# Decoder-layer kernel: two PSUM banks for the last output-projection tiles, three-way split of the expert hidden tile, early Exp table load, later final-norm factors

A Trainium2 kernel in raw Bass, reviewed for correctness before it was run.

## The reference

~~~python
import numpy as np
import jax
import jax.numpy as jnp
def _softmax(x, axis=-1):
    return jax.nn.softmax(x, axis=axis)
def _gelu(x):
    return jax.nn.gelu(x, approximate=True)
def _silu(x):
    return jax.nn.silu(x)
def _sigmoid(x):
    return jax.nn.sigmoid(x)
def _layernorm(x, axis=-1, eps=1e-05):
    m = jnp.mean(x, axis=axis, keepdims=True)
    v = jnp.var(x, axis=axis, keepdims=True)
    return (x - m) / jnp.sqrt(v + eps)
def _scatter_add(tgt, idx, src, axis=0):
    return tgt.at[idx].add(src)
def _segment_sum(src, seg, n):
    return jax.ops.segment_sum(src, seg, n)
kernel_name = 'mk_decoder_postln_d1_seqx_r8_180b69'
def setup_inputs(seed: int=0):
    np.random.seed(seed)
    _w = jnp.asarray
    def _rec_inputs():
        import jax
        import jax.numpy as jnp
        _rk = jax.random.key(seed)
        x = -0.000125 + 0.9999 * jax.random.normal(jax.random.fold_in(_rk, 1), (4, 256, 256), jnp.float32)
        _lenS = 256 - jax.random.randint(jax.random.fold_in(_rk, 7), (4,), 0, max(1, 256 // 4) + 1, jnp.int32)
        _lenS2 = 256 - jax.random.randint(jax.random.fold_in(_rk, 8), (4,), 0, max(1, 256 // 4) + 1, jnp.int32)
        _ctx_2048P = jax.random.normal(jax.random.fold_in(_rk, 11), (4, 16, 256), jnp.float32)
        _ctx_2048c = jax.random.dirichlet(jax.random.fold_in(_rk, 511), 0.3 * jnp.ones((16,), jnp.float32), (4, 256))
        _ctx_2048t = jnp.einsum('bsk,bkd->bsd', _ctx_2048c, _ctx_2048P)
        _ctx_2048t = _ctx_2048t * jax.lax.rsqrt(jnp.mean(jnp.square(_ctx_2048t)) + 1e-12) * 0.953939
        ctx_2048 = 1.72703e-05 + 1.00003 * (_ctx_2048t + 0.3 * jax.random.normal(jax.random.fold_in(_rk, 611), (4, 256, 256), jnp.float32))
        return (x, ctx_2048)
    x, ctx_2048 = _rec_inputs()
    def _L0_attn_setup():
        import jax, jax.numpy as jnp
        import numpy as np
        key = jax.random.key(seed)
        ks = jax.random.split(key, 5)
        B, S, D = (1, 512, 256)
        H, Dh = (16, 128)
        scale = 1.0 / np.sqrt(D).astype(np.float32)
        return {'x': jax.random.normal(ks[0], (B, S, D), dtype=jnp.float32), 'W_K': jax.random.normal(ks[1], (H, Dh, D), dtype=jnp.float32) * scale, 'W_Q': jax.random.normal(ks[2], (H, Dh, D), dtype=jnp.float32) * scale, 'W_V': jax.random.normal(ks[3], (H, Dh, D), dtype=jnp.float32) * scale, 'W_O': jax.random.normal(ks[4], (D, H * Dh), dtype=jnp.float32) * scale}
    _L0_attn_all = _L0_attn_setup()
    _L0_attn_in = {k: v for k, v in _L0_attn_all.items() if k in ('W_K', 'W_Q', 'W_V', 'W_O')}
    del _L0_attn_all
    def _L0_xattn_setup():
        import jax, jax.numpy as jnp
        import numpy as np
        DIM = 256
        NH = 16
        HD = DIM // NH
        EPS = 1e-06
        IMG_LEN = 257
        def rms_norm(x, w, eps=EPS):
            xf = x.astype(jnp.float32)
            y = xf * jax.lax.rsqrt(jnp.mean(xf * xf, axis=-1, keepdims=True) + eps)
            return y.astype(x.dtype) * w
        def linear(x, w, b):
            return jnp.einsum('blc,oc->blo', x, w) + b
        def attention(q, k, v):
            scale = 1.0 / jnp.sqrt(jnp.asarray(HD, q.dtype))
            scores = jnp.einsum('bqhd,bkhd->bhqk', q, k) * scale
            probs = jax.nn.softmax(scores, axis=-1)
            return jnp.einsum('bhqk,bkhd->bqhd', probs, v)
        key = jax.random.key(seed)
        ks = jax.random.split(key, 12)
        B, L = (2, 1024)
        s = 0.02
        inp = {'x': jax.random.normal(ks[0], (B, L, DIM), jnp.float32), 'context': jax.random.normal(ks[1], (B, 769, DIM), jnp.float32), 'q_w': jax.random.normal(ks[2], (DIM, DIM), jnp.float32) * s, 'q_b': jnp.zeros((DIM,), jnp.float32), 'k_w': jax.random.normal(ks[3], (DIM, DIM), jnp.float32) * s, 'k_b': jnp.zeros((DIM,), jnp.float32), 'v_w': jax.random.normal(ks[4], (DIM, DIM), jnp.float32) * s, 'v_b': jnp.zeros((DIM,), jnp.float32), 'k_img_w': jax.random.normal(ks[5], (DIM, DIM), jnp.float32) * s, 'k_img_b': jnp.zeros((DIM,), jnp.float32), 'v_img_w': jax.random.normal(ks[6], (DIM, DIM), jnp.float32) * s, 'v_img_b': jnp.zeros((DIM,), jnp.float32), 'o_w': jax.random.normal(ks[7], (DIM, DIM), jnp.float32) * s, 'o_b': jnp.zeros((DIM,), jnp.float32), 'norm_q_w': jnp.ones((DIM,), jnp.float32), 'norm_k_w': jnp.ones((DIM,), jnp.float32), 'norm_k_img_w': jnp.ones((DIM,), jnp.float32)}
        return inp
    _L0_xattn_all = _L0_xattn_setup()
    _L0_xattn_in = {k: v for k, v in _L0_xattn_all.items() if k in ('q_w', 'q_b', 'k_w', 'k_b', 'v_w', 'v_b', 'k_img_w', 'k_img_b', 'v_img_w', 'v_img_b', 'o_w', 'o_b', 'norm_q_w', 'norm_k_w', 'norm_k_img_w')}
    del _L0_xattn_all
    def _L0_ffn_setup():
        import jax, jax.numpy as jnp
        import numpy as np
        B, S, D, F, E, K = (2, 256, 256, 1024, 8, 2)
        key = jax.random.key(seed)
        k0, k1, k2, k3 = jax.random.split(key, 4)
        scale = lambda k, shape, fan_in: jax.random.normal(k, shape, jnp.float32) * fan_in ** (-0.5)
        return {'inputs': jax.random.normal(k0, (B, S, D), jnp.float32), 'gate_w': scale(k1, (D, E), D), 'gate_b': jnp.zeros((E,), jnp.float32), 'w1': scale(k2, (E, D, F), D), 'b1': jnp.zeros((E, F), jnp.float32), 'w2': scale(k3, (E, F, D), F), 'b2': jnp.zeros((E, D), jnp.float32)}
    _L0_ffn_all = _L0_ffn_setup()
    _L0_ffn_in = {k: v for k, v in _L0_ffn_all.items() if k in ('gate_w', 'gate_b', 'w1', 'b1', 'w2', 'b2')}
    del _L0_ffn_all
    return {'x': x, 'ctx_2048': ctx_2048, 'L0_attn_W_K': _L0_attn_in['W_K'], 'L0_attn_W_Q': _L0_attn_in['W_Q'], 'L0_attn_W_V': _L0_attn_in['W_V'], 'L0_attn_W_O': _L0_attn_in['W_O'], 'L0_xattn_q_w': _L0_xattn_in['q_w'], 'L0_xattn_q_b': _L0_xattn_in['q_b'], 'L0_xattn_k_w': _L0_xattn_in['k_w'], 'L0_xattn_k_b': _L0_xattn_in['k_b'], 'L0_xattn_v_w': _L0_xattn_in['v_w'], 'L0_xattn_v_b': _L0_xattn_in['v_b'], 'L0_xattn_k_img_w': _L0_xattn_in['k_img_w'], 'L0_xattn_k_img_b': _L0_xattn_in['k_img_b'], 'L0_xattn_v_img_w': _L0_xattn_in['v_img_w'], 'L0_xattn_v_img_b': _L0_xattn_in['v_img_b'], 'L0_xattn_o_w': _L0_xattn_in['o_w'], 'L0_xattn_o_b': _L0_xattn_in['o_b'], 'L0_xattn_norm_q_w': _L0_xattn_in['norm_q_w'], 'L0_xattn_norm_k_w': _L0_xattn_in['norm_k_w'], 'L0_xattn_norm_k_img_w': _L0_xattn_in['norm_k_img_w'], 'L0_ffn_gate_w': _L0_ffn_in['gate_w'], 'L0_ffn_gate_b': _L0_ffn_in['gate_b'], 'L0_ffn_w1': _L0_ffn_in['w1'], 'L0_ffn_b1': _L0_ffn_in['b1'], 'L0_ffn_w2': _L0_ffn_in['w2'], 'L0_ffn_b2': _L0_ffn_in['b2']}
def reference(x, ctx_2048, L0_attn_W_K, L0_attn_W_Q, L0_attn_W_V, L0_attn_W_O, L0_xattn_q_w, L0_xattn_q_b, L0_xattn_k_w, L0_xattn_k_b, L0_xattn_v_w, L0_xattn_v_b, L0_xattn_k_img_w, L0_xattn_k_img_b, L0_xattn_v_img_w, L0_xattn_v_img_b, L0_xattn_o_w, L0_xattn_o_b, L0_xattn_norm_q_w, L0_xattn_norm_k_w, L0_xattn_norm_k_img_w, L0_ffn_gate_w, L0_ffn_gate_b, L0_ffn_w1, L0_ffn_b1, L0_ffn_w2, L0_ffn_b2):
    import jax
    import jax.numpy as jnp
    def _L0_attn_ref(x, W_K, W_Q, W_V, W_O):
        import jax, jax.numpy as jnp
        import numpy as np
        b, pos, d_model = x.shape
        d_head = W_K.shape[1]
        k = jnp.einsum('ihd,bpd->biph', W_K, x)
        q = jnp.einsum('ihd,bpd->biph', W_Q, x)
        v = jnp.einsum('ihd,bpd->biph', W_V, x)
        scores = jnp.einsum('biph,biqh->biqp', k, q)
        mask = jnp.tril(jnp.ones((pos, pos), dtype=x.dtype))
        masked = scores * mask - jnp.float32(10000000000.0) * (1.0 - mask)
        attn = jax.nn.softmax(masked / jnp.sqrt(jnp.float32(d_head)), axis=-1)
        z = jnp.einsum('biqp,biph->biqh', attn, v)
        z_flat = jnp.transpose(z, (0, 2, 1, 3)).reshape(b, pos, -1)
        out = jnp.einsum('df,bqf->bqd', W_O, z_flat)
        return out
    def _L0_xattn_ref(x, context, q_w, q_b, k_w, k_b, v_w, v_b, k_img_w, k_img_b, v_img_w, v_img_b, o_w, o_b, norm_q_w, norm_k_w, norm_k_img_w):
        import jax, jax.numpy as jnp
        import numpy as np
        DIM = 256
        NH = 16
        HD = DIM // NH
        EPS = 1e-06
        IMG_LEN = 257
        def rms_norm(x, w, eps=EPS):
            xf = x.astype(jnp.float32)
            y = xf * jax.lax.rsqrt(jnp.mean(xf * xf, axis=-1, keepdims=True) + eps)
            return y.astype(x.dtype) * w
        def linear(x, w, b):
            return jnp.einsum('blc,oc->blo', x, w) + b
        def attention(q, k, v):
            scale = 1.0 / jnp.sqrt(jnp.asarray(HD, q.dtype))
            scores = jnp.einsum('bqhd,bkhd->bhqk', q, k) * scale
            probs = jax.nn.softmax(scores, axis=-1)
            return jnp.einsum('bhqk,bkhd->bqhd', probs, v)
        B, L, _ = x.shape
        ctx_img = context[:, :IMG_LEN]
        ctx_txt = context[:, IMG_LEN:]
        q = rms_norm(linear(x, q_w, q_b), norm_q_w).reshape(B, L, NH, HD)
        k = rms_norm(linear(ctx_txt, k_w, k_b), norm_k_w).reshape(B, -1, NH, HD)
        v = linear(ctx_txt, v_w, v_b).reshape(B, -1, NH, HD)
        k_img = rms_norm(linear(ctx_img, k_img_w, k_img_b), norm_k_img_w).reshape(B, -1, NH, HD)
        v_img = linear(ctx_img, v_img_w, v_img_b).reshape(B, -1, NH, HD)
        img_x = attention(q, k_img, v_img)
        txt_x = attention(q, k, v)
        out = (txt_x + img_x).reshape(B, L, DIM)
        return linear(out, o_w, o_b)
    def _L0_ffn_ref(inputs, gate_w, gate_b, w1, b1, w2, b2):
        import jax, jax.numpy as jnp
        import numpy as np
        B, S, D, F, E, K = (2, 256, 256, 1024, 8, 2)
        x = inputs.reshape(-1, inputs.shape[-1])
        n = x.shape[0]
        gate_probs = jax.nn.softmax(x @ gate_w + gate_b, axis=-1)
        weights, selected = jax.lax.top_k(gate_probs, K)
        weights = weights / jnp.sum(weights, axis=-1, keepdims=True)
        comb = jnp.zeros((n, E), x.dtype).at[jnp.arange(n)[:, None], selected].set(weights)
        h = jax.nn.gelu(jnp.einsum('nd,edf->enf', x, w1) + b1[:, None, :])
        expert_out = jnp.einsum('enf,efd->end', h, w2) + b2[:, None, :]
        out = jnp.einsum('ne,end->nd', comb, expert_out)
        return out.reshape(inputs.shape[:-1] + (out.shape[-1],))
    x = _layernorm(x + _L0_attn_ref(x, L0_attn_W_K, L0_attn_W_Q, L0_attn_W_V, L0_attn_W_O), axis=-1)
    x = _layernorm(x + _L0_xattn_ref(x, ctx_2048, L0_xattn_q_w, L0_xattn_q_b, L0_xattn_k_w, L0_xattn_k_b, L0_xattn_v_w, L0_xattn_v_b, L0_xattn_k_img_w, L0_xattn_k_img_b, L0_xattn_v_img_w, L0_xattn_v_img_b, L0_xattn_o_w, L0_xattn_o_b, L0_xattn_norm_q_w, L0_xattn_norm_k_w, L0_xattn_norm_k_img_w), axis=-1)
    x = _layernorm(x + _L0_ffn_ref(x, L0_ffn_gate_w, L0_ffn_gate_b, L0_ffn_w1, L0_ffn_b1, L0_ffn_w2, L0_ffn_b2), axis=-1)
    return x
_drawn_inputs = setup_inputs
def setup_inputs(seed=0):
    import zlib
    import numpy as np
    out = dict(_drawn_inputs(seed))
    spreads = {'L0_xattn_q_b': (0.0, 0.312),
     'L0_xattn_k_b': (0.0, 0.1),
     'L0_xattn_v_b': (0.0, 0.1),
     'L0_xattn_k_img_b': (0.0, 0.61),
     'L0_xattn_v_img_b': (0.0, 0.1),
     'L0_xattn_o_b': (0.0, 0.1),
     'L0_xattn_norm_q_w': (1.0, 0.6),
     'L0_xattn_norm_k_w': (1.0, 0.2),
     'L0_xattn_norm_k_img_w': (1.0, 0.6),
     'L0_ffn_gate_b': (0.0, 0.1),
     'L0_ffn_b1': (0.0, 0.1),
     'L0_ffn_b2': (0.0, 0.1)}
    factors = {}
    for name, (base, spread) in spreads.items():
        noise = np.random.default_rng([zlib.crc32(name.encode()), seed]).standard_normal(out[name].shape)
        drawn = base * np.exp(spread * noise) if base else spread * noise
        out[name] = jnp.asarray(drawn.astype(out[name].dtype))
    for name, factor in factors.items():
        out[name] = (out[name] * factor).astype(out[name].dtype)
    return out
~~~

## The kernel before

This version passed the check below.

Parts that the change does not touch are left out, as marked.

~~~python
import concourse.bass as bass
from concourse import mybir
from contextlib import ExitStack
def build_decoder_layer(nc, xT_d, x_d, w_attn_d, ctxT_d, w_x_d, qb_d, kb_d, vb_d, ob_d, nq_d, nk_d,
                        gate_w_d, gate_b_d, w1_d, b1_d, w2_d, b2_d, xs_d, ys_d, out_d):
    f32 = mybir.dt.float32
    f32r = mybir.dt.float32r
    bf16 = mybir.dt.bfloat16
    u32 = mybir.dt.uint32
    i32 = mybir.dt.int32
    ALU = mybir.AluOpType
    ACT = mybir.ActivationFunctionType
    AX = mybir.AxisListType
    P = 128
    D = 256
    DC = D // P
    B = x_d.shape[1] // 2
    TT = x_d.shape[1]
    N = TT * P
    S = N // B
    PAIRS = w_attn_d.shape[0]
    H = 2 * PAIRS
    DH = P
    STEPS = H * B
    XH = 16
    XD = D // XH
    ITEMS = XH * B
    E = w1_d.shape[0]
    F = w1_d.shape[3]
    FC = F // P
    SCALE = float(DH) ** -0.5
    XSCALE = float(XD) ** -0.5
    MASKED = 1e10 * SCALE
    LN_EPS = 1e-5
    RMS_EPS = 1e-6
    PART = 512
    BIG = 3.0e38
    RSQRT_SEED = 1597463007.0
    AWAY = 4.0 * E * N
    CAP = N
    ctx = ExitStack()
    with ctx:
        def sem(name):
            return ctx.enter_context(nc.semaphore(name))
        def sb(stack, name, shape, dt=f32):
            return stack.enter_context(nc.sbuf_tensor(name, shape, dt))
        acc = sb(ctx, "acc", [P, TT, D])
        ident = sb(ctx, "ident", [P, P])
        stats = sb(ctx, "stats", [P, TT, 6])
        mv = sb(ctx, "mv", [P, TT, 2])
        rstd = sb(ctx, "rstd", [P, TT])
        shift = sb(ctx, "shift", [P, TT])
        nt_a = sb(ctx, "nt_a", [P, TT])
        nt_b = sb(ctx, "nt_b", [P, TT])
        nt_c = sb(ctx, "nt_c", [P, TT])
        eps_ln = sb(ctx, "eps_ln", [P, 1])
        eps_rms = sb(ctx, "eps_rms", [P, 1])
        kss = sb(ctx, "kss", [P, TT])
        qss = sb(ctx, "qss", [P, TT])
        krs = sb(ctx, "krs", [P, TT])
        qrs = sb(ctx, "qrs", [P, TT])
        ctxT = sb(ctx, "ctxT", [P, DC, N])
        w_x = sb(ctx, "w_x", [P, 4, DC, D])
        rows_bc = sb(ctx, "rows_bc", [P, 5, D])
        vb_col = sb(ctx, "vb_col", [P, DC])
# ... lines 66 to 106 left out
        QT = [sb(s1, f"QT{i}", [P, N]) for i in range(2)]
        KT = [sb(s1, f"KT{i}", [P, N]) for i in range(2)]
        V = sb(s1, "V", [P, TT, 2 * DH])
        Sm = [sb(s1, f"Sm{i}", [P, 384]) for i in range(2)]
        Pr = [sb(s1, f"Pr{i}", [P, 384]) for i in range(2)]
        PT = [sb(s1, f"PT{i}", [P, 384]) for i in range(2)]
# ... lines 113 to 120 left out
        QA = [sb(s2, f"QA{i}", [P, XH // 2, S], f32r) for i in range(2)]
        QB = [sb(s2, f"QB{i}", [P, XH // 2, S], f32r) for i in range(2)]
# ... lines 123 to 130 left out
        XK = [XK0, XK1]
# ... lines 132 to 154 left out
        bank = [ctx.enter_context(nc.psum_tensor(f"bank{i}", [P, 512], f32)) for i in range(8)]
        ps_qk = bank[0:2]
        ps_s = bank[2:4]
        ps_t = bank[4]
        ps_v = bank[5]
        ps_o = bank[6]
        ps_z = bank[7]
        ps_stack = bank[0:2]
        ps_xt = bank[6:8]
        names = """x_in0 x_in1 acc_in wqk_in0 wqk_in1 wv_in wo_in misc_in
            x0_written slots_zeroed
            zeroed ident_ready mask_ready x_split wqk_hi_ready wqk_split wv_hi_ready wv_split wo_hi_ready wo_split
            qk_done qk_evac v_done v_evac s_done s_masked exp_done rinv_ready p_norm pt_done pt_evac
            pv_done zhi_ready zlo_ready o_done o_added chain
            x1_ready xt_done xt_evac
            xk_done xv_done k_ready k_ss v_ready q_done q_ready q_ss
            pool_step krs_ready stats_ready rstd_ready weights_ready stack_ready stk_done stk_evac_act stk_evac_dve qzero_ready vzero_ready vd_ready
            xs_done xmax_ready xexp_done xrinv_ready xp_norm xpt_done xpt_evac xpv_done xz_evac
            xo_done xbias_ready xo_added
            x2_ready x2t_done x2t_evac g_in g_done sub_ready gexp_done sel_ready rank_done rank_read slots_ready cum_ready
            xs_written w_in0 w_in1 b2_in xg_in xgt_done xgt_ready h_done h_gelu h_hi_ready h_split w2_hi_ready w2_split y_done y_evac y_stored
            ylo_in yhi_in0 yhi_in1 yhi_in2 yhi_in3 yhi_in4 yhi_in5 yhi_in6 yhi_in7 var_ready root_ready factors_ready out_ready out_written""".split()
        s = {n: sem(n) for n in names}
        block = ctx.enter_context(nc.Block())
        def pairs_loop(eng, body):
            body(0, first_pair=True)
            with eng.Fori(1, PAIRS - 1) as p:
                body(p)
            body(PAIRS - 1, last_pair=True)
        ROUNDS = [(0, TT - 2), (TT - 2, TT)]
        H_PARTS = (0, 5)
        STACK_AT = (6, 7, 8, 9, 11, 12, 13, 14)
        def stack_parts(u, normed):
            k = u // 2 % 2
            parts = stack[u % 2][:, :, :]
            if k == 1:
                hi = parts[:, :, 0:2 * XD].rearrange("p h (a d) -> p h a d", a=2)
                lo = parts[:, :, 2 * XD:4 * XD].rearrange("p h (a d) -> p h a d", a=2)
            else:
                four = parts.rearrange("p h (a c d) -> p h a c d", a=2, c=2)
                hi, lo = four[:, :, :, 0, :], four[:, :, :, 1, :]
            whole = normed[:, :].rearrange("p (h d) -> p h d", h=XH).unsqueeze(2).to_broadcast([P, XH, 2, XD])
            return hi, lo, whole
        @block.sync
        def _(sp):
# ... lines 200 to 205 left out
            sp.dma_start(w_raw[:, 3, :], w_attn_d[0, :, 3, :]).then_inc(s["wo_in"], 16)
            sp.dma_start(acc[:, :, :], x_d).then_inc(s["acc_in"], 16)
            sp.wait_ge(s["wqk_split"], 1)
            sp.dma_start(w_raw[:, 0, :], w_attn_d[1, :, 0, :]).then_inc(s["wqk_in0"], 16)
# ... lines 210 to 222 left out
            def next_parts(p):
# ... lines 224 to 234 left out
                sp.dma_start(w_raw[:, 1, :], w_attn_d[bass.ds(p + 2, 1), :, 1, :]).then_inc(s["wqk_in1"], 16)
            with sp.Fori(0, PAIRS - 2) as p:
                next_parts(p)
            sp.wait_ge(s["wo_split"], PAIRS - 1)
            sp.dma_start(w_raw[:, 3, :], w_attn_d[PAIRS - 1, :, 3, :]).then_inc(s["wo_in"], 16)
            for d, e in [(xs_d, e) for e in range(PAIRS - 2, E)] + [(ys_d, e) for e in range(PAIRS - 1, E)]:
                sp.dma_start(d[e * N:(e + 1) * N, :].rearrange("(a b) d -> a (b d)", a=P),
                             w1[0][:, :, :].rearrange("p c f -> p (c f)")).then_inc(s["slots_zeroed"], 16)
# ... lines 243 to 260 left out
                lo = hi
            sp.wait_ge(s["xgt_done"], lo + 1)
            sp.dma_start(xg[:, :], xs_d[0:P, :]).then_inc(s["xg_in"], 16)
            for t in range(TT):
                sp.wait_ge(s["out_ready"], t + 1)
                sp.dma_start(out_d[:, t, :], acc[:, t, :]).then_inc(s["out_written"], 16)
            sp.wait_ge(s["out_written"], 16 * TT)
        @block.gpsimd
        def _(pool):
            g = nc.gpsimd
            pool.sem_inc(s["xgt_done"], 1)
            pool.sem_inc(s["h_gelu"], FC)
            pool.sem_inc(s["h_split"], 2)
            pool.sem_inc(s["y_done"], 1)
            pool.sem_inc(s["y_evac"], 1)
            g.memset(ident[:, :], 0.0).then_inc(s["zeroed"], 1)
            g.memset(mask[:, :], 0.0).then_inc(s["zeroed"], 1)
            g.memset(before[:, :], 0.0).then_inc(s["zeroed"], 1)
            pool.wait_ge(s["zeroed"], 3)
            g.affine_select(out=ident[:, :], in_=ident[:, :], compare_op=ALU.not_equal, fill=1.0,
                            base=0, pattern=[[-1, P]], channel_multiplier=1).then_inc(s["ident_ready"], 1)
            for at in (0, 256):
                g.affine_select(out=mask[:, at:at + P], in_=mask[:, at:at + P], compare_op=ALU.is_ge,
                                fill=MASKED, base=0, pattern=[[-1, P]],
                                channel_multiplier=1).then_inc(s["mask_ready"], 1)
            g.affine_select(out=before[:, :], in_=before[:, :], compare_op=ALU.is_ge, fill=1.0,
                            base=0, pattern=[[-1, P]], channel_multiplier=1).then_inc(s["ident_ready"], 1)
            g.memset(ones_bf[:, :], 1.0).then_inc(s["ident_ready"], 1)
# ... lines 289 to 303 left out
            def split_wo(p, first_pair=False):
                pool.wait_ge(s["wo_in"], 16 * p + 16)
                if not first_pair:
                    pool.wait_ge(s["o_done"], TT * p)
                split(3, wo_hi, wo_lo, s["wo_hi_ready"], p + 1, s["wo_split"])
# ... lines 309 to 325 left out
            pool.wait_ge(s["qk_done"], 4 * H)
            pool.wait_ge(s["v_done"], TT * PAIRS)
            pool.wait_ge(s["wo_split"], PAIRS)
            for i in range(2):
                g.memset(QA[i][:, :, :].bitcast(f32), 0.0).then_inc(s["qzero_ready"], 1)
# ... lines 331 to 365 left out
            stack_make(1)
            pool.wait_ge(s["o_added"], STEPS)
            for i in range(2):
                g.memset(Vd[i][:, :, :, :], 0.0).then_inc(s["vzero_ready"], 1)
# ... lines 370 to 388 left out
            for t in range(TT):
                g.tensor_tensor(acc[:, t, :], acc[:, t, :], rows_bc[:, 2, :], ALU.add).then_inc(s["xbias_ready"], 1)
            q_scale(4, TT)
            for b in range(2, B):
# ... lines 393 to 398 left out
            rsqrt(rstd, mv[:, 0:TT - 2, 1], 1.0, LN_EPS, 0, TT - 2)
            pool.sem_inc(s["rstd_ready"], 1)
            pool.wait_ge(s["slots_zeroed"], 16 * (2 * E - 1))
            for r, (t0, t1) in enumerate(ROUNDS):
                pool.wait_ge(s["slots_ready"], r + 1)
                for t in range(t0, t1):
                    for k in range(2):
                        g.indirect_dma_start(xs_d, bass.IndirectOffsetOnAxis(ap=slot_i[:, t, k:k + 1], axis=0),
                                             acc[:, t, :], None).then_inc(s["xs_written"], 16)
            pool.wait_ge(s["cum_ready"], 1)
            lo = 0
# ... lines 410 to 417 left out
                            .then_inc(s["ylo_in"], 16)
                with pool.Fori(lo, hi) as i:
                    pool.wait_ge(s["y_evac"], i + 2)
                    row = nc.s_assert_within((i - lo) * P + e * CAP, e * CAP, (e + 1) * CAP - P,
                                             skip_runtime_bounds_check_because="an expert has at most CAP tokens")
                    g.dma_start(ys_d[bass.ds(row, P), :], ys[:, :]).then_inc(s["y_stored"], 16)
                lo = hi
            pool.wait_ge(s["y_stored"], lo * 16 + 16)
            pool.nop(nofuse=True)
            for t in range(TT):
                g.indirect_dma_start(y_hi[:, t, :], None, ys_d,
                                     bass.IndirectOffsetOnAxis(ap=slot_i[:, t, 1:2], axis=0)).then_inc(s[f"yhi_in{t}"], 16)
        def stack_reads(n):
            batch, m = n // 8, n % 8
            return (6 * batch + (m // 2 + 1 if m < 4 else m - 1), 6 * batch + ((m + 1) // 2 if m < 4 else m - 1))
        @block.tensor
        def _(pe):
            mm = nc.tensor.matmul
            def three(out, lh, ll, rh, rl, start, stop):
                mm(out, lh, rh, start=start, stop=False)
                mm(out, lh, rl, start=False, stop=False)
                return mm(out, ll, rh, start=False, stop=stop)
            def qk_unit(p, hh, u, fill=False):
                n = 8 * p + 4 * hh + u
                if u == 0:
                    pe.wait_ge(s["wqk_split"], 2 * p + hh + 1)
                if not (fill and u < 2):
                    pe.wait_ge(s["qk_evac"], n - 1)
                cols = slice(u // 2 * 512, u // 2 * 512 + 512)
                for c in range(DC):
                    a = u % 2 * 256 + c * P
                    last = three(ps_qk[u % 2][:, :], wqk_hi[hh][:, a:a + P], wqk_lo[hh][:, a:a + P],
                                 xT_hi[:, c, cols], xT_lo[:, c, cols], c == 0, c == DC - 1)
                last.then_inc(s["qk_done"], 1)
            def v_unit(p, t, fill=False):
                if t == 0:
                    pe.wait_ge(s["wv_split"], p + 1)
                if not (fill and t == 0):
                    pe.wait_ge(s["v_evac"], TT * p + t)
                for c in range(DC):
                    last = three(ps_v[:, 0:D], xT_hi[:, c, t * P:(t + 1) * P], xT_lo[:, c, t * P:(t + 1) * P],
                                 wv_hi[:, c * 256:(c + 1) * 256], wv_lo[:, c * 256:(c + 1) * 256],
                                 c == 0, c == DC - 1)
                last.then_inc(s["v_done"], 1)
            def scores(p, st, first_pair):
                hh, b = st // B, st % B
                pe.wait_ge(s["qk_evac"], 8 * p + 4 * hh + 2 * (b // 2) + 2)
                if not (first_pair and st < 2):
                    pe.wait_ge(s["s_masked"], 8 * p + st - 1)
                ps, q_, k_ = ps_s[st % 2], QT[hh], KT[hh]
                at = b * S
                mm(ps[:, 0:P], q_[:, at:at + P], k_[:, at:at + P], start=True, stop=True)
                mm(ps[:, P:P + S], q_[:, at + P:at + S], k_[:, at:at + S], start=True, stop=True)\
                    .then_inc(s["s_done"], 1)
            def transposes(i, buf, fill=False):
                pe.wait_ge(s["p_norm"], i + 1)
                if not fill:
                    pe.wait_ge(s["pt_evac"], i)
                for k in range(3):
                    last = nc.tensor.transpose(ps_t[:, k * P:(k + 1) * P], Pr[buf][:, k * P:(k + 1) * P], ident[:, :])
                last.then_inc(s["pt_done"], 1)
            def pv(p, st, fill=False):
                hh, b = st // B, st % B
                i = 8 * p + st
                pe.wait_ge(s["v_evac"], TT * p + 2 * b + 2)
                pe.wait_ge(s["pt_evac"], i + 1)
                if not fill:
                    pe.wait_ge(s["zlo_ready"], i)
                mm(ps_z[:, 0:S], V[:, 2 * b, hh * DH:(hh + 1) * DH], PT[st % 2][:, 0:S], start=True, stop=False)
                mm(ps_z[:, P:S], V[:, 2 * b + 1, hh * DH:(hh + 1) * DH], PT[st % 2][:, S:S + P],
                   start=False, stop=True).then_inc(s["pv_done"], 1)
            def o_unit(p, t, fill=False):
                if t == 0:
                    pe.wait_ge(s["wo_split"], p + 1)
                pe.wait_ge(s["zlo_ready"], 8 * p + 5 + t // 2)
                if not fill:
                    pe.wait_ge(s["o_added"], TT * p + t)
                for hh in range(2):
                    last = three(ps_o[:, 0:D], z_hi[:, hh, t * P:(t + 1) * P], z_lo[:, hh, t * P:(t + 1) * P],
                                 wo_hi[:, hh * D:(hh + 1) * D], wo_lo[:, hh * D:(hh + 1) * D], hh == 0, hh == 1)
                last.then_inc(s["o_done"], 1)
            def xk_unit(t):
                pe.wait_ge(s["misc_in"], 16 * 8)
                pe.wait_ge(s["v_evac"], TT * PAIRS)
                if t >= 1:
                    pe.wait_ge(s["k_ready"], t)
                for c in range(DC):
                    last = mm(ps_v[:, 0:D], ctxT[:, c, t * P:(t + 1) * P], w_x[:, 1, c, :],
                              start=c == 0, stop=c == DC - 1)
                last.then_inc(s["xk_done"], 1)
            def xv_unit(t):
# ... lines 509 to 515 left out
            def attend(p, first_pair=False, last_pair=False):
                for st in range(8):
                    hh = st // B
                    prev_p, prev = (p, st - 1) if st else (p - 1, 7)
                    started = st > 0 or not first_pair
                    v_tiles = [(p, 4 + 2 * st), (p, 5 + 2 * st)] if st < 2 else \
                        [(p + 1, 2 * (st - 6)), (p + 1, 2 * (st - 6) + 1)] if st >= 6 and not last_pair else []
                    o_tiles = [(p - 1, 2 + 2 * st), (p - 1, 3 + 2 * st)] if st < 3 and not first_pair else \
                        [(p, 0), (p, 1)] if st == 7 else []
                    if v_tiles:
                        v_unit(*v_tiles[0])
# ... lines 527 to 529 left out
                    if o_tiles:
                        o_unit(*o_tiles[0], fill=first_pair and st == 7)
                    if started:
                        transposes(8 * p + st - 1, (st - 1) % 2, fill=first_pair and st == 1)
                    if hh == 0:
                        qk_unit(p, 1, st)
                    elif not last_pair:
# ... lines 537 to 613 left out
            def x_pv(j):
# ... lines 615 to 619 left out
                if h % 8 == 0:
                    if g < 2:
                        pe.wait_ge(s["q_ready"], 4 if g == 0 else TT)
                    else:
                        pe.wait_ge(s["xz_evac"], g - 1)
# ... lines 625 to 725 left out
            for e in range(E):
# ... lines 727 to 729 left out
                with pe.Fori(lo, hi) as i:
                    pe.wait_ge(s["xgt_ready"], i + 1)
                    for f in range(FC):
                        pe.wait_ge(s["h_gelu"], i * FC + f + FC - 3)
                        for c in range(DC):
                            last = mm(bank[f % 4][:, 0:P], w1e[:, c, f * P:(f + 1) * P], xgT[:, c, :],
                                      start=c == 0, stop=c == DC - 1)
                        last.then_inc(s["h_done"], 1)
                    xg_transposes(i * 16 + 32)
                    pe.wait_ge(s["y_evac"], i + 1)
                    pe.wait_ge(s["w2_split"], e + 1)
                    for f in range(FC):
                        if f in H_PARTS:
                            pe.wait_ge(s["h_split"], i * 2 + 3 + H_PARTS.index(f))
                        last = three(bank[5][:, 0:D], hT_hi[:, f, :], hT_lo[:, f, :], w2_hi[e % 2][:, f, :],
                                     w2_lo[:, f, :], f == 0, f == FC - 1)
                    last.then_inc(s["y_done"], 1)
                lo = hi
        @block.scalar
        def _(act):
            A = nc.scalar.activation
            def qk_evac(p, hh, u):
                act.wait_ge(s["qk_done"], 8 * p + 4 * hh + u + 1)
                dst = (QT if u % 2 == 0 else KT)[hh][:, u // 2 * 512:u // 2 * 512 + 512]
                A(dst, ps_qk[u % 2][:, :], ACT.Copy, scale=1.0 if u % 2 == 0 else -SCALE).then_inc(s["qk_evac"], 1)
            def v_evac(p, t):
                act.wait_ge(s["v_done"], TT * p + t + 1)
                A(V[:, t, :], ps_v[:, 0:D], ACT.Copy).then_inc(s["v_evac"], 1)
            def z_high(p, st):
                hh, b = st // B, st % B
                act.wait_ge(s["pv_done"], 8 * p + st + 1)
                A(z_hi[:, hh, b * S:(b + 1) * S], ps_z[:, 0:S], ACT.Copy).then_inc(s["zhi_ready"], 1)
            def exps(p, st, first_pair):
                buf = st % 2
                act.wait_ge(s["s_masked"], 8 * p + st + 1)
                if not (first_pair and st < 2):
                    act.wait_ge(s["pt_done"], 8 * p + st - 1)
                A(Pr[buf][:, 0:P], Sm[buf][:, 0:P], ACT.Exp, bias=nmax[buf][:, 0:1], scale=-1.0,
                  accum_out=rsum[buf][:, 0:1])
                A(Pr[buf][:, P:384], Sm[buf][:, P:384], ACT.Exp, bias=nmax[buf][:, 1:2], scale=-1.0,
                  accum_out=rsum[buf][:, 1:2]).then_inc(s["exp_done"], 1)
            def k_squares(t):
                act.wait_ge(s["k_ready"], t + 1)
                if t >= 1:
                    act.wait_ge(s["k_ss"], t)
# ... lines 775 to 778 left out
            def evacuate(p, first_pair=False, last_pair=False):
                for st in range(8):
                    v_tiles = [(p, 4 + 2 * st), (p, 5 + 2 * st)] if st < 2 else \
                        [(p + 1, 2 * (st - 6)), (p + 1, 2 * (st - 6) + 1)] if st >= 6 and not last_pair else []
                    if st >= 2 or not first_pair:
# ... lines 784 to 852 left out
            def gate_exp():
                act.wait_ge(s["sub_ready"], 1)
                A(probs[:, :, :], logits[:, :, :], ACT.Exp).then_inc(s["gexp_done"], 1)
            def norm_root(count, a, z):
                act.wait_ge(s["var_ready"], count)
                A(rstd[:, a:z], mv[:, a:z, 1], ACT.Sqrt, bias=eps_ln[:, 0:1]).then_inc(s["root_ready"], 1)
            z_high(PAIRS - 1, 7)
            act.wait_ge(s["k_ss"], TT)
            A(krs[:, :], kss[:, :], ACT.Sqrt, scale=1.0 / D, bias=eps_rms[:, 0:1]).then_inc(s["root_ready"], 1)
            stack_read(0)
            norm_root(1, 0, TT // 2)
            stack_read(2)
            norm_root(2, TT // 2, TT)
            act.wait_ge(s["misc_in"], 16 * 8)
            for t in range(TT):
                xt_evac(t)
                if t == 2:
                    q_squares(0)
                    q_squares(1)
                    act.wait_ge(s["q_ss"], 2)
                    A(qrs[:, 0:2], qss[:, 0:2], ACT.Sqrt, scale=1.0 / D, bias=eps_rms[:, 0:1])\
                        .then_inc(s["root_ready"], 1)
            for n in range(4, 8):
                stack_read(n)
            for j in range(ITEMS):
                b, h = j // XH, j % XH
                if j >= 2:
                    xpt_evac(j - 2)
                x_exps(j)
                if b == 0 and h in (1, 3, 5, 7):
                    if h == 1:
                        q_squares(2)
                        q_squares(3)
                    q_squares(4 + h // 2)
                if b + 1 < B and h - 1 in STACK_AT:
                    stack_read(8 * (b + 1) + STACK_AT.index(h - 1))
                if b == B - 1:
                    if h in (10, 11):
# ... lines 891 to 909 left out
            lo = 0
            for e in range(E):
                hi = act.value_load(cum_i[0:1, e:e + 1], min_val=1, max_val=3 * E)
                if 1 <= e < E - 1:
                    act.wait_ge(s["y_done"], lo + 1)
                    d = s[f"w_in{(e + 1) % 2}"]
                    act.dma_start(w1[(e + 1) % 2][:, :, :], w1_d[e + 1]).then_inc(d, 16)
                    act.dma_start(w2[(e + 1) % 2][:, :, :], w2_d[e + 1]).then_inc(d, 16)
                with act.Fori(lo, hi) as i:
                    for f in range(FC):
                        act.wait_ge(s["h_done"], i * FC + f + 1)
                        if f in H_PARTS:
                            act.wait_ge(s["h_split"], i * 2 + 1 + H_PARTS.index(f))
                        A(hT[:, f, :], bank[f % 4][:, 0:P], ACT.Gelu_apprx_tanh, bias=b1[:, e, f:f + 1])\
                            .then_inc(s["h_gelu"], 1)
                if e + 1 < E:
                    w2_high(e + 1)
                lo = hi
            for g in range(TT // 2):
                norm_root(4 + g, 2 * g, 2 * g + 2)
                act.wait_ge(s["factors_ready"], g + 1)
                for t in (2 * g, 2 * g + 1):
                    A(acc[:, t, :], acc[:, t, :], ACT.Identity, scale=rstd[:, t:t + 1], bias=shift[:, t:t + 1])\
                        .then_inc(s["out_ready"], 1)
        @block.vector
        def _(dve):
# ... lines 936 to 941 left out
            def inverse(dst, count):
                dve.wait_ge(s["root_ready"], count)
                return v.reciprocal(dst, dst)
            def split_x(half):
                cols = slice(half * 512, (half + 1) * 512)
# ... lines 947 to 954 left out
            def mask_max(p, st, first_pair):
                buf = st % 2
                dve.wait_ge(s["s_done"], 8 * p + st + 1)
                if not (first_pair and st < 2):
                    dve.wait_ge(s["exp_done"], 8 * p + st - 1)
                dve.nop(nofuse=True)
                for a, z in ((0, P), (P, 384)):
                    last = v.tensor_tensor_reduce(out=Sm[buf][:, a:z], in0=ps_s[buf][:, a:z], in1=mask[:, a:z],
                                                  scale=1.0, scalar=BIG, op0=ALU.add, op1=ALU.min,
                                                  accum_out=nmax[buf][:, (a > 0):(a > 0) + 1])
                last.then_inc(s["s_masked"], 1)
            def pt_evac(i, buf, fill=False):
                dve.wait_ge(s["pt_done"], i + 1)
                if not fill:
                    dve.wait_ge(s["pv_done"], i - 1)
                v.tensor_copy(PT[buf][:, :], ps_t[:, 0:384]).then_inc(s["pt_evac"], 1)
            def o_add(p, t, start=False):
                m = TT * p + t
                dve.wait_ge(s["o_done"], m + 1)
                if not start:
                    dve.wait_ge(s["o_added"], m)
                v.tensor_tensor(acc[:, t, :], acc[:, t, :], ps_o[:, 0:D], ALU.add).then_inc(s["o_added"], 1)
            def z_low(p, st):
                hh, b = st // B, st % B
                dve.wait_ge(s["zhi_ready"], 8 * p + st + 1)
                cols = slice(b * S, (b + 1) * S)
                v.tensor_tensor(z_lo[:, hh, cols], ps_z[:, 0:S], z_hi[:, hh, cols].bitcast(f32), ALU.subtract)\
                    .then_inc(s["zlo_ready"], 1)
            def normalise(i, buf):
                dve.wait_ge(s["exp_done"], i + 1)
                v.reciprocal(rinv[buf][:, :], rsum[buf][:, :]).then_inc(s["rinv_ready"], 1)
                dve.wait_ge(s["rinv_ready"], i + 1)
                v.tensor_scalar(Pr[buf][:, 0:P], Pr[buf][:, 0:P], rinv[buf][:, 0:1], None, ALU.mult)
                v.tensor_scalar(Pr[buf][:, P:384], Pr[buf][:, P:384], rinv[buf][:, 1:2], None, ALU.mult)\
                    .then_inc(s["p_norm"], 1)
            def k_add(t):
                dve.wait_ge(s["xk_done"], t + 1)
                if t == 0:
                    dve.wait_ge(s["misc_in"], 16 * 8)
                v.tensor_tensor(k_tok[:, t, :], ps_v[:, 0:D], rows_bc[:, 1, :], ALU.add).then_inc(s["k_ready"], 1)
            def soften(p, first_pair=False, last_pair=False):
                for st in range(8):
                    o_tiles = [(p - 1, 2 + 2 * st), (p - 1, 3 + 2 * st)] if st < 3 and not first_pair else \
                        [(p, 0), (p, 1)] if st == 7 else []
                    if 1 <= st < 4 and not first_pair:
                        o_add(p - 1, 1 + 2 * st)
                    if st == 0 and not first_pair:
                        o_add(p - 1, 1)
                    if st >= 2 or not first_pair:
                        z_low(*((p, st - 2) if st >= 2 else (p - 1, st + 6)))
                    if last_pair and 2 <= st < 6:
                        k_add(2 * (st - 2))
                    mask_max(p, st, first_pair)
                    if o_tiles:
                        o_add(*o_tiles[0], start=first_pair)
                    if st > 0 or not first_pair:
                        pt_evac(8 * p + st - 1, (st - 1) % 2, fill=first_pair and st < 3)
                    normalise(8 * p + st, st % 2)
                    if last_pair and 2 <= st < 6:
# ... lines 1014 to 1053 left out
            def q_add(t):
                dve.wait_ge(s["q_done"], t + 1)
                ps = bank[4 + t % 2] if t < 4 else bank[5]
                v.tensor_tensor(q_tok[:, t, :], ps[:, 0:D], rows_bc[:, 0, :], ALU.add).then_inc(s["q_ready"], 1)
            def x_max(j):
                dve.wait_ge(s["xs_done"], j + 1)
# ... lines 1060 to 1069 left out
            def xo_add(t, stats_sem="chain"):
                dve.wait_ge(s["xo_done"], t + 1)
                dve.wait_ge(s["xbias_ready"], TT)
                v.tensor_tensor(acc[:, t, :], acc[:, t, :], ps_stack[t % 2][:, 0:D], ALU.add).then_inc(s["xo_added"], 1)
                dve.wait_ge(s["xo_added"], t + 1)
                if stats_sem == "chain":
# ... lines 1076 to 1169 left out
            stack_read(1)
            dve.wait_ge(s["o_added"], STEPS)
            norm_half(0)
            stack_read(3)
# ... lines 1174 to 1229 left out
                    last = v.tensor_tensor(w2_lo[:, f:f + 2, :], w2[e % 2][:, f:f + 2, :],
                                           w2_hi[e % 2][:, f:f + 2, :].bitcast(f32), ALU.subtract)
                last.then_inc(s["w2_split"], 1)
            gate_weights()
            slot_weights()
            dve.wait_ge(s["b2_in"], 16)
            xgt_evac(2)
            lo = 0
            for e in range(E):
                hi = dve.value_load(cum_i[0:1, e:e + 1], min_val=1, max_val=3 * E)
                w2_low(e)
                with dve.Fori(lo, hi) as i:
                    for q in range(2):
                        part = slice(H_PARTS[q], (H_PARTS + (FC,))[q + 1])
                        dve.wait_ge(s["h_gelu"], i * FC + FC + part.stop)
                        if q == 0:
                            dve.wait_ge(s["y_done"], i + 1)
                        v.tensor_copy(hT_hi[:, part, :], hT[:, part, :]).then_inc(s["h_hi_ready"], 1)
                        dve.wait_ge(s["h_hi_ready"], i * 2 + q + 1)
                        v.tensor_tensor(hT_lo[:, part, :], hT[:, part, :], hT_hi[:, part, :].bitcast(f32),
                                        ALU.subtract).then_inc(s["h_split"], 1)
                    xgt_evac(i + 3)
                    dve.wait_ge(s["y_done"], i + 2)
                    dve.wait_ge(s["y_stored"], i * 16 + 16)
                    v.tensor_tensor(ys[:, :], bank[5][:, 0:D], b2[:, e, :], ALU.add).then_inc(s["y_evac"], 1)
                lo = hi
            for t in range(TT):
                dve.wait_ge(s["ylo_in"], 16 * TT)
                last = v.scalar_tensor_tensor(out=acc[:, t, :], in0=y_lo[:, t, :], scalar=w_lh[:, t, 0:1],
                                              in1=acc[:, t, :], op0=ALU.mult, op1=ALU.add)
            chained(last)
            def factors(g):
                two = slice(2 * g, 2 * g + 2)
                chained(inverse(rstd[:, two], 6 + g))
                v.scalar_tensor_tensor(out=shift[:, two], in0=mv[:, two, 0], scalar=-1.0, in1=rstd[:, two],
                                       op0=ALU.mult, op1=ALU.mult).then_inc(s["factors_ready"], 1)
            for g in range(TT // 2):
                pair = (2 * g, 2 * g + 1)
                for t in pair:
                    dve.wait_ge(s[f"yhi_in{t}"], 16)
                    last = v.scalar_tensor_tensor(out=acc[:, t, :], in0=y_hi[:, t, :], scalar=w_lh[:, t, 1:2],
                                                  in1=acc[:, t, :], op0=ALU.mult, op1=ALU.add)
                chained(last)
                for t in pair:
                    last = v.bn_stats(stats[:, t, :], acc[:, t, :])
                chained(last)
                for t in pair:
                    last = v.bn_aggr(mv[:, t, :], stats[:, t, :])
                last.then_inc(s["var_ready"], 1)
                factors(g)
def kernel(**inputs):
    import numpy as np
    import concourse.bacc as bacc
    from concourse.bass_utils import run_bass_kernel_spmd
    g = {k: np.asarray(a) for k, a in inputs.items()}
    P = 128
    def chunks(a):
        n = a.shape[-2] // P
        b = a.reshape(*a.shape[:-2], n, P, a.shape[-1])
        return np.moveaxis(b, -3, -2)
    x = g["x"].reshape(-1, g["x"].shape[-1])
    c = g["ctx_2048"].reshape(-1, x.shape[1])
    pairs = g["L0_attn_W_Q"].shape[0] // 2
    def per_head(w):
        t = chunks(np.swapaxes(w, 1, 2))
        t = t.reshape(pairs, 2, *t.shape[1:])
        return np.moveaxis(t, 1, 2).reshape(pairs, P, 2, -1)
    wv = chunks(np.swapaxes(g["L0_attn_W_V"], 1, 2))
    wv = wv.reshape(pairs, 2, *wv.shape[1:])
# ... lines 1299 to 1316 left out
    for name, a in laid.items():
        a = np.ascontiguousarray(a)
        arrays["in_" + name] = a
        args.append(nc.dram_tensor("in_" + name, a.shape, mybir.dt.from_np(a.dtype), kind="ExternalInput").ap())
    tiles = x.shape[0] // P
    slots = g["L0_ffn_w1"].shape[0] * x.shape[0]
    args.append(nc.dram_tensor("x_slots", (slots, x.shape[1]), mybir.dt.float32, kind="Internal").ap())
    args.append(nc.dram_tensor("y_slots", (slots, x.shape[1]), mybir.dt.float32, kind="Internal").ap())
    out = nc.dram_tensor("out", (P, tiles, x.shape[1]), mybir.dt.float32, kind="ExternalOutput").ap()
# ... lines 1326 to 1330 left out
~~~

## The change

The change removes stalls at four places. The last head pair's output-projection tiles alternate between `ps_o` and the now idle `ps_v`, so the tensor engine can run one tile ahead of the vector engine's adds. The expert hidden tile is split into high and low parts in three pieces instead of two, so the second matmul can start earlier. A one-column Exp after the query-norm Sqrt brings the table in before the cross-attention softmax, and in the final norm the factors of one tile pair are computed behind the next pair's accumulation.

~~~diff
--- before.py
+++ after.py
@@ -49,8 +49,9 @@
         stats = sb(ctx, "stats", [P, TT, 6])
         mv = sb(ctx, "mv", [P, TT, 2])
         rstd = sb(ctx, "rstd", [P, TT])
         shift = sb(ctx, "shift", [P, TT])
+        warm = sb(ctx, "warm", [P, 1])
         nt_a = sb(ctx, "nt_a", [P, TT])
         nt_b = sb(ctx, "nt_b", [P, TT])
         nt_c = sb(ctx, "nt_c", [P, TT])
         eps_ln = sb(ctx, "eps_ln", [P, 1])
@@ -181,9 +182,10 @@
             with eng.Fori(1, PAIRS - 1) as p:
                 body(p)
             body(PAIRS - 1, last_pair=True)
         ROUNDS = [(0, TT - 2), (TT - 2, TT)]
-        H_PARTS = (0, 5)
+        H_PARTS = (0, 3, 6)
+        NP = len(H_PARTS)
         STACK_AT = (6, 7, 8, 9, 11, 12, 13, 14)
         def stack_parts(u, normed):
             k = u // 2 % 2
             parts = stack[u % 2][:, :, :]
@@ -269,9 +271,9 @@
         def _(pool):
             g = nc.gpsimd
             pool.sem_inc(s["xgt_done"], 1)
             pool.sem_inc(s["h_gelu"], FC)
-            pool.sem_inc(s["h_split"], 2)
+            pool.sem_inc(s["h_split"], NP)
             pool.sem_inc(s["y_done"], 1)
             pool.sem_inc(s["y_evac"], 1)
             g.memset(ident[:, :], 0.0).then_inc(s["zeroed"], 1)
             g.memset(mask[:, :], 0.0).then_inc(s["zeroed"], 1)
@@ -426,8 +428,10 @@
             pool.nop(nofuse=True)
             for t in range(TT):
                 g.indirect_dma_start(y_hi[:, t, :], None, ys_d,
                                      bass.IndirectOffsetOnAxis(ap=slot_i[:, t, 1:2], axis=0)).then_inc(s[f"yhi_in{t}"], 16)
+        def o_bank(p, t):
+            return ps_v if isinstance(p, int) and p == PAIRS - 1 and t >= 3 and t % 2 == 1 else ps_o
         def stack_reads(n):
             batch, m = n // 8, n % 8
             return (6 * batch + (m // 2 + 1 if m < 4 else m - 1), 6 * batch + ((m + 1) // 2 if m < 4 else m - 1))
         @block.tensor
@@ -489,12 +493,16 @@
             def o_unit(p, t, fill=False):
                 if t == 0:
                     pe.wait_ge(s["wo_split"], p + 1)
                 pe.wait_ge(s["zlo_ready"], 8 * p + 5 + t // 2)
-                if not fill:
+                ps = o_bank(p, t)
+                if isinstance(p, int) and p == PAIRS - 1 and t >= 3:
+                    pe.wait_ge(s["k_ready"], TT)
+                    pe.wait_ge(s["o_added"], TT * p + t - 1)
+                elif not fill:
                     pe.wait_ge(s["o_added"], TT * p + t)
                 for hh in range(2):
-                    last = three(ps_o[:, 0:D], z_hi[:, hh, t * P:(t + 1) * P], z_lo[:, hh, t * P:(t + 1) * P],
+                    last = three(ps[:, 0:D], z_hi[:, hh, t * P:(t + 1) * P], z_lo[:, hh, t * P:(t + 1) * P],
                                  wo_hi[:, hh * D:(hh + 1) * D], wo_lo[:, hh * D:(hh + 1) * D], hh == 0, hh == 1)
                 last.then_inc(s["o_done"], 1)
             def xk_unit(t):
                 pe.wait_ge(s["misc_in"], 16 * 8)
@@ -739,9 +747,9 @@
                     pe.wait_ge(s["y_evac"], i + 1)
                     pe.wait_ge(s["w2_split"], e + 1)
                     for f in range(FC):
                         if f in H_PARTS:
-                            pe.wait_ge(s["h_split"], i * 2 + 3 + H_PARTS.index(f))
+                            pe.wait_ge(s["h_split"], i * NP + NP + 1 + H_PARTS.index(f))
                         last = three(bank[5][:, 0:D], hT_hi[:, f, :], hT_lo[:, f, :], w2_hi[e % 2][:, f, :],
                                      w2_lo[:, f, :], f == 0, f == FC - 1)
                     last.then_inc(s["y_done"], 1)
                 lo = hi
@@ -871,8 +879,9 @@
                     q_squares(1)
                     act.wait_ge(s["q_ss"], 2)
                     A(qrs[:, 0:2], qss[:, 0:2], ACT.Sqrt, scale=1.0 / D, bias=eps_rms[:, 0:1])\
                         .then_inc(s["root_ready"], 1)
+                    A(warm[:, :], eps_rms[:, :], ACT.Exp)
             for n in range(4, 8):
                 stack_read(n)
             for j in range(ITEMS):
                 b, h = j // XH, j % XH
@@ -918,9 +927,9 @@
                 with act.Fori(lo, hi) as i:
                     for f in range(FC):
                         act.wait_ge(s["h_done"], i * FC + f + 1)
                         if f in H_PARTS:
-                            act.wait_ge(s["h_split"], i * 2 + 1 + H_PARTS.index(f))
+                            act.wait_ge(s["h_split"], i * NP + 1 + H_PARTS.index(f))
                         A(hT[:, f, :], bank[f % 4][:, 0:P], ACT.Gelu_apprx_tanh, bias=b1[:, e, f:f + 1])\
                             .then_inc(s["h_gelu"], 1)
                 if e + 1 < E:
                     w2_high(e + 1)
@@ -972,9 +981,9 @@
                 m = TT * p + t
                 dve.wait_ge(s["o_done"], m + 1)
                 if not start:
                     dve.wait_ge(s["o_added"], m)
-                v.tensor_tensor(acc[:, t, :], acc[:, t, :], ps_o[:, 0:D], ALU.add).then_inc(s["o_added"], 1)
+                v.tensor_tensor(acc[:, t, :], acc[:, t, :], o_bank(p, t)[:, 0:D], ALU.add).then_inc(s["o_added"], 1)
             def z_low(p, st):
                 hh, b = st // B, st % B
                 dve.wait_ge(s["zhi_ready"], 8 * p + st + 1)
                 cols = slice(b * S, (b + 1) * S)
@@ -1238,15 +1247,15 @@
             for e in range(E):
                 hi = dve.value_load(cum_i[0:1, e:e + 1], min_val=1, max_val=3 * E)
                 w2_low(e)
                 with dve.Fori(lo, hi) as i:
-                    for q in range(2):
+                    for q in range(NP):
                         part = slice(H_PARTS[q], (H_PARTS + (FC,))[q + 1])
                         dve.wait_ge(s["h_gelu"], i * FC + FC + part.stop)
                         if q == 0:
                             dve.wait_ge(s["y_done"], i + 1)
                         v.tensor_copy(hT_hi[:, part, :], hT[:, part, :]).then_inc(s["h_hi_ready"], 1)
-                        dve.wait_ge(s["h_hi_ready"], i * 2 + q + 1)
+                        dve.wait_ge(s["h_hi_ready"], i * NP + q + 1)
                         v.tensor_tensor(hT_lo[:, part, :], hT[:, part, :], hT_hi[:, part, :].bitcast(f32),
                                         ALU.subtract).then_inc(s["h_split"], 1)
                     xgt_evac(i + 3)
                     dve.wait_ge(s["y_done"], i + 2)
@@ -1269,15 +1278,17 @@
                     dve.wait_ge(s[f"yhi_in{t}"], 16)
                     last = v.scalar_tensor_tensor(out=acc[:, t, :], in0=y_hi[:, t, :], scalar=w_lh[:, t, 1:2],
                                                   in1=acc[:, t, :], op0=ALU.mult, op1=ALU.add)
                 chained(last)
+                if g >= 1:
+                    factors(g - 1)
                 for t in pair:
                     last = v.bn_stats(stats[:, t, :], acc[:, t, :])
                 chained(last)
                 for t in pair:
                     last = v.bn_aggr(mv[:, t, :], stats[:, t, :])
                 last.then_inc(s["var_ready"], 1)
-                factors(g)
+            factors(TT // 2 - 1)
 def kernel(**inputs):
     import numpy as np
     import concourse.bacc as bacc
     from concourse.bass_utils import run_bass_kernel_spmd
~~~

## The check

The check is the build for the chip, then a run in the instruction-level simulator with its race detector on. The run must end, and the outputs must be finite and agree with the reference within bounds. The ways it can end:

A. it passes
B. a data race: two accesses to the same memory (SBUF, PSUM or DRAM) that nothing orders, a PSUM bank conflict among them
C. a semaphore race: a wait that different increments can meet, or an increment or clear that is not ordered with a wait and can change what the wait sees
D. deadlock or hang: instructions wait on each other for ever, whether the build finds the cycle, the simulator stops, or the run times out
E. NaN or inf turns up in an output or on the way
F. wrong values: finite, but they differ from the reference by more than the check allows
G. a read of memory that was never written or still holds another tile's data, or an access out of bounds
H. the build refuses the kernel: no space, an operand or instruction that the hardware rules do not allow, or a check of the builder such as low-precision accumulation
I. the chip stops the program with an error

## The review, before the run

Sizes: TT = 8, PAIRS = 8, FC = 8, STEPS = 64.

**Output-projection banks (highest risk).** `o_bank` picks `ps_v` (bank 5) only for an integer `p == PAIRS - 1` with t = 3, 5, 7. Inside `Fori`, `p` is not an int. In the last body, the tiles of `p - 1` carry p = 6. So only the tail changes, and `o_unit` and `o_add` call the same function.

Waits with TT*p = 56:
- t=2 uses `ps_o` and waits for `o_added` ≥ 58, as before.
- t=3 uses `ps_v` and waits for `k_ready` ≥ 8 and `o_added` ≥ 58.
- t=4 uses `ps_o`, last read by add 2, and waits for 59. That add makes 59.
- t=5 uses `ps_v`, last read by add 3, and waits for 60. That add makes 60.
- t=6 waits for 61 (add 4) and t=7 for 62 (add 5). Both are exact.

`o_add` still waits for `o_done` ≥ m+1, and the matmuls finish in order. The Trainium skill's PSUM page says engines must be kept apart by bank. Here PE writes one bank while DVE reads the other.

Earlier users of bank 5: `xk_unit` waits for `v_evac` ≥ TT*PAIRS, which closes the ACT reads. `k_add` on DVE is closed by `k_ready` ≥ TT. The eight `k_add` calls belong to steps 2 to 5 of the last pair, before the tail, so that wait cannot deadlock. The other waits are weaker than before.

First later user: `q_add` reads bank 5 for t = 1. Those matmuls need the transposed x1, and DVE runs `dve.wait_ge(s["o_added"], STEPS)` before `norm_half(0)`. The dependency chain therefore orders add 7 before them.

Not visible: the body of `xv_unit`. If it wrote `ps_v`, a `v_ready` wait would be missing. `xk_unit` guards the bank only with `v_evac` and `k_ready`, and `ps_qk` is free in the last pair from step 4, so another bank is likelier. This place deserves the least trust.

**Expert split.** Parts are 0:3, 3:6 and 6:8. Pool primes `h_split` with NP = 3. After trip i, part q, the count is 3 + 3i + q + 1.
- PE waits for `i * NP + NP + 1 + q`: exact.
- ACT, before overwriting part q of `hT` in trip i, needs trip i-1's part q, count 3i + q + 1. It waits for exactly that, and trip 0 is met by the priming.
- `h_hi_ready` waits for 3i + q + 1 with no priming: exact.
- `h_gelu` is primed with 8, and the wait `i * FC + FC + part.stop` covers columns through `part.stop - 1`.
- DVE overwrites `hT_hi` and `hT_lo` only after `y_done` ≥ i+1 at q = 0, which covers all three parts.

No cycle appears between these two waits: on `h_gelu` part q needs only this trip's gelus, and on `h_split` each gelu needs only the previous trip's split. The multiplier 3 is the first visible one on a loop register that is not a power of two. Nothing shown suggests products are restricted.

**Final norm.** `factors(g-1)` now follows the accumulation of pair g. ACT raises `root_ready` to 6+(g-1) after `var_ready` 4+(g-1), which DVE raised in the previous trip. ACT then waits for `factors_ready` g, and DVE needs nothing from ACT beyond that root. The closing `factors(TT // 2 - 1)` makes the fourth increment. The `mv`, `rstd`, `shift` and `acc` columns of the two pairs are disjoint, and `bn_stats` still follows `chained(last)`.

**Warm Exp.** `eps_rms` has already served as a Sqrt bias on ACT, so it is written. `warm` is written once and never read. exp(1e-6) is finite. Table choice does not alter later results. The added SBUF is one fp32 per partition before any padding.

**Numerics, shapes.** The same products are summed in the same order. The slices stay within FC.

Chances: A 87%, B 5%, C 1%, D 2%, E 0.5%, F 2%, G 0.5%, H 1.5%, I 0.5%.

Forecast: A.

## The result

The version passed the check.

## Which parts matter

Each of these was run through the same check:

- the change without its part at lines 493 to 743 (from `if not fill:`) of the kernel before: failed with a data race ("RaceCondition: Single-core race (core 0) / READ(hT_hi) without proper synchronization with prior op WRITE(hT_hi) which is DVE instruction #1086, but this READ is only synchronized with DVE instructions through #1085. / Prior Instruction I-6951 : DVE TensorCopy wait:S[y_done]>=R[DVE_tmp_6948] out=[dt.float32r@hT_hi_set:[[1024, 128], [1, 384]]] in=[dt.float32@hT_set:[[1024, 128], [1, 384]]]  update:S[h_hi_ready]++1")
- the change without its part at lines 875 to 922 (from `for n in range(4, 8):`) of the kernel before: passed the check

## Why

**Expert loop, tensor engine side.** This is the place that a run decides. `pool.sem_inc(s["h_split"], NP)` starts the count at 3, and part q of trip i brings it to 3i + q + 4. PE waits for `i * NP + NP + 1 + H_PARTS.index(f)`, the same number, before it reads `hT_hi` and `hT_lo`.

The run without the part at lines 493 to 743 put back the old PE wait, `i * 2 + 3 + H_PARTS.index(f)`, beside the new priming and the new `H_PARTS`. In trip 0 at f = 0 that asks for 3, which the priming alone meets. From there it falls short by i + 1.

The race report fits. The unordered write is a DVE `TensorCopy` into `hT_hi` that waits on `y_done`, a wait the code gives only `if q == 0`. It is therefore the copy of part 0.

**Expert loop, scalar engine side.** ACT overwrites `hT` in trip i after DVE has read it in trip i-1. The new wait, `i * NP + 1 + H_PARTS.index(f)`, counts this exactly. Yet the run that restored the old wait, and dropped the warm Exp, passed.

The code explains this. ACT also waits for `h_done` at `i * FC + f + 1`. PE issues trip i's first matmuls after its trip i-1 wait at f = 6, which asks for 3(i-1) + 3 + 1 + 2 = 3i + 3. That is all three parts of trip i-1, so PE already carries the order. The warm Exp is not needed for correctness either.

**Priming.** With 2 left in `pool.sem_inc`, trip 0 would end at 5. PE stands at f = 6 of the second matmul and asks for 6, before its `y_done` increment. DVE, past its three parts, stands at `dve.wait_ge(s["y_done"], i + 2)`. PE would wait for a split that DVE makes only in a later trip, and DVE would wait for PE's `y_done`. Not run.

**DVE's own order.** `i * NP + q + 1` on `h_hi_ready` matches one unprimed increment per part. The old multiplier would let part 0 of trip 1 pass at 3, reached in trip 0. Not run.

**Two output banks.** Only integer `p == PAIRS - 1` with t = 3, 5 or 7 moves to `ps_v`, and both engines ask `o_bank`. Tiles t ≥ 3 wait for `o_added` at TT*p + t - 1. Add t-2 raises exactly that count, and for t ≥ 4 it is the last add from the same bank. Tile 3 is covered by `pe.wait_ge(s["k_ready"], TT)`, since in the code shown `k_add` is the last earlier reader of bank 5. The `o_added` wait at tile 3 points the same way: it asks for add 1, which DVE issues after add 0 in step 7, behind the `k_add` calls of steps 2 to 5. Not run alone.

The failed run also sent PE back to `ps_o` while `o_add` still read `ps_v`. Its printed report names only `hT_hi`, so it says nothing separate about the bank waits. They rest on the count and on the whole version's pass.

**Final norm.** `factors(g - 1)` needs a root that ACT raises after the previous trip's `var_ready`. ACT then waits for factors that DVE makes after the next pair's accumulation, which does not need ACT. The closing `factors(TT // 2 - 1)` gives the fourth increment; without it ACT would wait for ever at `factors_ready` 4. Not run.

**Not settled.** The bank waits, the `h_hi_ready` count and the final norm were not isolated. No timing is shown, so no stall is known to be shorter.

## On a chip

The simulator pass does not show that the four changes save time, nor where the Exp table load is placed; nothing shown measures either. PE and DVE now work on banks 5 and 6 in alternation, and the Trainium skill's PSUM page says an overlap in one bank and quadrant raises an error on the chip; that none occurs rests on the `o_done`, `o_added` and `k_ready` waits in the code.

## The review in hindsight

The forecast was right. The deciding step for the expert loop was the count "PE waits for `i * NP + NP + 1 + q`: exact", made against "the count is 3 + 3i + q + 1". The run that restored the old PE wait failed at exactly that relation, for part 0 of `hT_hi`. The tile-by-tile table of `o_added` values answered the bank question by counting too, apart from the unseen `xv_unit`; no run isolated it.

One finding stopped short. Of ACT's wait the review says "It waits for exactly that", which is true, but it treats that wait as what protects `hT`. A run with the old, weaker count passed. PE's own `h_split` wait, followed by `h_done`, already orders trip i's gelus behind all three splits of trip i-1. Following `h_done` back into the previous trip of the PE loop would have shown which of the two waits carries the weight.

The least trust went to bank 5 and the unseen `xv_unit`. The whole version passed with the race detector on. The worry rested on a body left out above and was marked as such.

## What to carry to other kernels

When a pipeline stage is cut into a different number of pieces, recompute the priming, the multiplier and the offset together on every engine that waits on that semaphore. A primed semaphore can meet a stale wait before any work is done: here the old count of 3 equalled the new priming of 3, and the result was a data race. Also trace which wait really carries an ordering, because an exact-looking wait may be covered by a chain through another engine, as the passing run with the old ACT wait shows.
